# A change to a kernel

A Trainium2 kernel in raw Bass. Each change is traced through the code before it is run; then its result is given, and at the end why.

## The inputs

From the reference program:

~~~python
kernel_name = 'mk_rec_standalone_d1_rec_r8_666160'
_drawn_inputs = setup_inputs
def setup_inputs(seed: int=0):
    np.random.seed(seed)
    _w = jnp.asarray
    def _rec_inputs():
        import jax
        import jax.numpy as jnp
        _rk = jax.random.key(seed)
        r_x_ids = jax.random.randint(jax.random.fold_in(_rk, 1), (12500,), 0, 12500, jnp.int32)
        return r_x_ids
    r_x_ids = _rec_inputs()
    def _L0_rec_setup():
        import jax, jax.numpy as jnp
        import numpy as np
        N = 12500
        E = 400000
        D = 128
        NEG_SLOPE = 0.2
        def _spmm(row, col, vals, x):
            msg = vals[:, None] * x[col]
            return jax.ops.segment_sum(msg, row, num_segments=N)
        def _layer(x_prev, row, col, vals, W_a, b_a, W_b, b_b):
            h = _spmm(row, col, vals, x_prev)
            z = (h + x_prev) @ W_a.T + b_a + h * x_prev @ W_b.T + b_b
            return jnp.where(z >= 0, z, NEG_SLOPE * z)
        key = jax.random.key(seed)
        ks = jax.random.split(key, 16)
        x_ids = jnp.arange(N, dtype=jnp.int64) if jax.config.jax_enable_x64 else jnp.arange(N, dtype=jnp.int32)
        row = jax.random.randint(ks[0], (E,), 0, N)
        col = jax.random.randint(ks[1], (E,), 0, N)
        vals = jax.random.uniform(ks[2], (E,), dtype=jnp.float32)
        def xavier(k, shape):
            fan_in, fan_out = (shape[1], shape[0])
            limit = float(np.sqrt(6.0 / (fan_in + fan_out)))
            return jax.random.uniform(k, shape, jnp.float32, -limit, limit)
        emb = xavier(ks[3], (N, D))
        inp = {'x_ids': x_ids, 'row': row, 'col': col, 'vals': vals, 'emb': emb}
        names = ['W1_1', 'W1_2', 'W2_1', 'W2_2', 'W3_1', 'W3_2']
        for i, nm in enumerate(names):
            inp[nm] = xavier(ks[4 + i], (D, D))
            inp['b' + nm[1:]] = jnp.zeros((D,), jnp.float32)
        return inp
    _L0_rec_all = _L0_rec_setup()
    _L0_rec_in = {k: v for k, v in _L0_rec_all.items() if k in ('row', 'col', 'vals', 'emb', 'W1_1', 'b1_1', 'W1_2', 'b1_2', 'W2_1', 'b2_1', 'W2_2', 'b2_2', 'W3_1', 'b3_1', 'W3_2', 'b3_2')}
    del _L0_rec_all
    return {'r_x_ids': r_x_ids, 'L0_rec_row': _L0_rec_in['row'], 'L0_rec_col': _L0_rec_in['col'], 'L0_rec_vals': _L0_rec_in['vals'], 'L0_rec_emb': _L0_rec_in['emb'], 'L0_rec_W1_1': _L0_rec_in['W1_1'], 'L0_rec_b1_1': _L0_rec_in['b1_1'], 'L0_rec_W1_2': _L0_rec_in['W1_2'], 'L0_rec_b1_2': _L0_rec_in['b1_2'], 'L0_rec_W2_1': _L0_rec_in['W2_1'], 'L0_rec_b2_1': _L0_rec_in['b2_1'], 'L0_rec_W2_2': _L0_rec_in['W2_2'], 'L0_rec_b2_2': _L0_rec_in['b2_2'], 'L0_rec_W3_1': _L0_rec_in['W3_1'], 'L0_rec_b3_1': _L0_rec_in['b3_1'], 'L0_rec_W3_2': _L0_rec_in['W3_2'], 'L0_rec_b3_2': _L0_rec_in['b3_2']}
def setup_inputs(seed=0):
    import zlib
    import numpy as np
    out = dict(_drawn_inputs(seed))
    spreads = {'L0_rec_b1_1': (0.0, 0.1),
     'L0_rec_b1_2': (0.0, 0.1),
     'L0_rec_b2_1': (0.0, 0.1),
     'L0_rec_b2_2': (0.0, 0.1),
     'L0_rec_b3_1': (0.0, 2.0),
     'L0_rec_b3_2': (0.0, 2.0)}
    factors = {'L0_rec_W1_2': 64.0}
    for name, (base, spread) in spreads.items():
        noise = np.random.default_rng([zlib.crc32(name.encode()), seed]).standard_normal(out[name].shape)
        drawn = base * np.exp(spread * noise) if base else spread * noise
        out[name] = jnp.asarray(drawn.astype(out[name].dtype))
    for name, factor in factors.items():
        out[name] = (out[name] * factor).astype(out[name].dtype)
    return out
~~~

## The kernel

This version passes the check below. Parts that the changes do not touch are left out, as marked.

~~~python
from contextlib import ExitStack
import concourse.bass as bass
from concourse import mybir
F32 = mybir.dt.float32
BF16 = mybir.dt.bfloat16
I32 = mybir.dt.int32
ALU = mybir.AluOpType
ACT = mybir.ActivationFunctionType
AX = mybir.AxisListType
P = 128
N = 12500
E = 400000
D = 128
LAYERS = 3
SLOPE = 0.2
DMA = 16
BLK = 250
# ... lines 18 to 31 stand in the diff
SUMMED = 5
SR = 5
STR = 3
assert NB % SR == 0 and (NB + 1) % STR == 0
PAIRS = CHUNKS // 2
OHW = LANES * NB
TABW = -(-TILES // P)
TAB = TABW * P
RUN = 8
RUNS = 4
SLOTS = RUN * RUNS
assert LANES * P + NB * 2 * (RUN - 1) <= P * SLOTS
DUNROLL = 10
XNEW = 5
DUMP = TAB * P // RUN
# ... lines 47 to 50 left out
XG = 4
XGROUPS = N // (HALF * XG)
# ... lines 53 to 55 left out
assert NB % XGROUPS == 0 and (XR * HX) % SR == 0 and XR * XG <= RING * GRP and XGROUPS % XR == 0
ROUND = 12582912.0
def graph_layers(nc, ids, row, col, vals, emb, weights, biases, out):
    ctx = ExitStack()
    with ctx:
        def sb(name, shape, dt=F32):
            return ctx.enter_context(nc.sbuf_tensor(name, shape, dt))
        def sem(name):
            return ctx.enter_context(nc.semaphore(name))
# ... lines 65 to 78 stand in the diff
        stage = sb("stage", [P, 2, SLOTS, 2])
        sums = sb("sums", [P, 2, LANES // SUMMED - 1, NB], BF16)
        w_sb = sb("w_sb", [P, LAYERS, 2, D])
        bias = sb("bias", [P, 3, LAYERS])
        b_now = sb("b_now", [P, 1])
        w_now = sb("w_now", [P, 2, D])
        iota_w = sb("iota_w", [P, BLK])
# ... lines 86 to 92 stand in the diff
        before_f = sb("before_f", [P, P])
        ones_b = sb("ones_b", [P, P], BF16)
        ident_b = sb("ident_b", [P, P], BF16)
        before = sb("before", [P, P], BF16)
        ids_c = sb("ids_c", [N // HALF, HALF], I32)
# ... lines 98 to 105 stand in the diff
        raw_row = flat[:, 0:COLS].bitcast(I32)
        raw_col = flat[:, COLS:2 * COLS].bitcast(I32)
        raw_val = flat[:, 2 * COLS:3 * COLS]
        packed = flat[:, 0:COLS]
        hb = hT[:, :].bitcast(BF16)
        block_of = hb[:, 0:COLS]
        OP0 = (COLS + 1) // 2
        to_part = [hT[:, OP0 + q * OPW:OP0 + (q + 1) * OPW].rearrange("p (l m) -> p l m", m=P) for q in range(2)]
        QB0 = OP0 + 2 * OPW
        places = hb[0:2, 2 * QB0:2 * QB0 + CHUNKS * NB]
        W0 = QB0 + (CHUNKS * NB + 1) // 2
        assert W0 + 6 * D <= N
        w_raw = hT[:, W0:W0 + 6 * D].rearrange("p (w d) -> p w d", d=D)
        FLAGW = OPW // 2
        assert 2 * FLAGW >= COLS
        ohb = oh_tab[:, :].bitcast(BF16)
        in_block = [hb[:, 2 * (OP0 + k * FLAGW):2 * (OP0 + k * FLAGW) + COLS] for k in range(4)] + [ohb[:, 0:COLS]]
        STEP0 = 2 * (OP0 + OPW)
        STEPW = RUNS * P + 2 * CHUNKS
        run_step = [hb[0:CHUNKS, STEP0 + r * STEPW:STEP0 + r * STEPW + RUNS * P] for r in range(STR)]
        run_diag = [hb[0:CHUNKS, STEP0 + r * STEPW + RUNS * P:STEP0 + (r + 1) * STEPW].rearrange("c (h m) -> c h m", h=2)
# ... lines 127 to 143 stand in the diff
        biased = [sel[:, 5, :], sel[:, 6, :]]
# ... lines 145 to 151 stand in the diff
        const_ready = sem("const_ready")
        edges_in = sem("edges_in")
        ids_in = sem("ids_in")
        w_in = sem("w_in")
        zero_filled = sem("zero_filled")
        zeros_ready = sem("zeros_ready")
        dve_link = sem("dve_link")
# ... lines 159 to 190 left out
        turned = sem("turned")
        turned_kept = [sem(f"turned_kept{f}") for f in range(2)]
        col_ready = sem("col_ready")
# ... lines 194 to 202 left out
        idx_ready = sem("idx_ready")
        pool_groups = sem("pool_groups")
        act_copies = sem("act_copies")
        gathered = [sem(f"gathered{g}") for g in range(RING)]
        sel_ready = sem("sel_ready")
        part_ready = sem("part_ready")
        part_added = sem("part_added")
# ... lines 210 to 215 left out
        biased_ready = sem("biased_ready")
        rows_ready = sem("rows_ready")
        new_ready = sem("new_ready")
        new_turned = sem("new_turned")
        xT_ready = sem("xT_ready")
        stored = [sem(f"stored{r}") for r in range(XNEW)]
# ... lines 222 to 229 stand in the diff
            rows = recs[:, 2 * field, :].rearrange("p (t g) -> p g t", g=TABW)
            for m, (f, g0, g1) in enumerate(TURNS):
                if f == field:
                    eng.wait_ge(turned, m + 1)
                    copy(rows[:, g0:g1, :], ps[:, m % 8, 0:(g1 - g0) * P].rearrange("p (g t) -> p g t", t=P),
                         *how).then_inc(turned_kept[f], 1)
        def all_blocks(eng, step):
            for k in range(DUNROLL):
                step(0, k, k)
            with eng.Fori(1, NB // DUNROLL - 1) as i:
                for k in range(DUNROLL):
                    step(i, k, None)
            for k in range(DUNROLL):
                step(NB // DUNROLL - 1, k, NB - DUNROLL + k)
        def block_before(i, k):
            return (i, k - 1) if k else (i - 1, DUNROLL - 1)
        last_block = (NB // DUNROLL - 1, DUNROLL - 1)
        def columns(i, k):
# ... lines 248 to 253 stand in the diff
            g = nc.gpsimd
            g.memset(ident[:, :], 0.0).then_inc(const_ready, 1)
            g.memset(ones_f[:, :], 1.0).then_inc(const_ready, 1)
            g.memset(ones_b[:, :], 1.0).then_inc(const_ready, 1)
            pool.wait_ge(const_ready, 3)
            g.affine_select(out=before_f[:, :], in_=ones_f[:, :], compare_op=ALU.is_gt, fill=0.0,
                            base=0, pattern=[[1, P]], channel_multiplier=-1).then_inc(const_ready, 1)
            g.affine_select(out=ident[:, :], in_=ident[:, :], compare_op=ALU.not_equal, fill=1.0,
                            base=0, pattern=[[-1, P]], channel_multiplier=1).then_inc(const_ready, 1)
            g.affine_select(out=before[:, :], in_=ones_b[:, :], compare_op=ALU.is_gt, fill=0.0,
                            base=0, pattern=[[1, P]], channel_multiplier=-1).then_inc(const_ready, 1)
            g.iota(iota_p[:, :], pattern=[[1, P]], base=0, channel_multiplier=0,
                   allow_small_or_imprecise_dtypes=True).then_inc(const_ready, 1)
            g.iota(iota_run[:, :], pattern=[[1, RUNS * P]], base=0, channel_multiplier=0,
                   allow_small_or_imprecise_dtypes=True).then_inc(const_ready, 1)
            g.iota(iota_b[:, :], pattern=[[1, NB]], base=0, channel_multiplier=0,
                   allow_small_or_imprecise_dtypes=True).then_inc(const_ready, 1)
            g.iota(iota_w[:, :], pattern=[[1, BLK]], base=0, channel_multiplier=0,
# ... lines 272 to 278 stand in the diff
            pool.sem_inc(x0_kept, 1)
            pool.sem_inc(part_ready, READYCREDIT)
            pool.sem_inc(part_added, ADDCREDIT)
            def taken_up():
                pool.sem_inc(pool_groups, 1)
            with pool.Fori(0, XOUT) as j:
                for q in range(XR):
                    pool.wait_ge(x0_idx, j * XR + (q + 1))
                    taken_up()
                    for k in range(q * XG, q * XG + XG):
                        pool.indirect_dma_start(
                            out=xg[0:HALF, k, :], out_offset=None, in_=emb,
                            in_offset=bass.IndirectOffsetOnAxis(ap=idx[0:HALF, k:k + 1], axis=0),
                        ).then_inc(x0_got[q], DMA)
            pool.wait_ge(zero_filled, 4 * DMA)
            def scatter(i, q, first):
                pool.wait_ge(stage_ready, i * 2 + (q + 1))
                if not (first and q == 0):
                    pool.wait_ge(scattered[1 - q], i * (RUNS * DMA) + q * (RUNS * DMA))
                taken_up()
                for k in range(RUNS):
                    pool.indirect_dma_start(
                        out=sorted_edges,
                        out_offset=bass.IndirectOffsetOnAxis(ap=run_idx[:, q, k:k + 1], axis=0),
                        in_=stage[:, q, k * RUN:(k + 1) * RUN, :].rearrange("p c f -> p (c f)"), in_offset=None,
                        compute_op=ALU.add,
                    ).then_inc(scattered[q], DMA)
            def move_vals(i, q):
                n = i * 2 + q
                pool.wait_ge(in_slot_ready, n + 1)
                g.tensor_tensor(moved[q][:, :, 1, :], in_slot[q],
                                raw_val[:, bass.ds(n * LANES, LANES)][:, :, None].to_broadcast([P, LANES, SLOTS]),
                                ALU.mult).then_inc(vals_moved, 1)
# ... lines 312 to 316 left out
            with pool.Fori(1, PAIRS) as i:
                move_vals(i, 1)
                scatter(i, 0, False)
                move_vals(i + 1, 0)
                scatter(i, 1, False)
            scatter(PAIRS, 0, False)
# ... lines 323 to 340 stand in the diff
                        pool.wait_ge(z_ready, la * NB + i * DUNROLL + (k - 1))
                    g.tensor_tensor(prodT[k % 2], hT[:, columns(i, k)], xT[:, columns(i, k)], ALU.mult).then_inc(prod_ready, 1)
                all_blocks(pool, product)
                for r in range(XNEW):
                    pool.wait_ge(stored[r], la * STORES + STORES)
        @block.sync
        def _(sp):
            for k, src in enumerate((row, col, vals)):
                dst = (raw_row, raw_col, raw_val)[k]
                sp.dma_start(dst, src.rearrange("(p c) -> p c", p=P)).then_inc(edges_in, DMA)
            sp.dma_start(ids_c[:, :], ids.rearrange("(c r) -> c r", r=HALF)).then_inc(ids_in, DMA)
            for k, w in enumerate(weights):
                sp.dma_start(w_raw[:, k, :], w).then_inc(w_in, DMA)
            for k, b in enumerate(biases):
                sp.dma_start(bias[:, 1 + k % 2, k // 2:k // 2 + 1], b.rearrange("(d a) -> d a", a=1)).then_inc(w_in, DMA)
            sp.wait_ge(zeros_ready, 1)
            fill = sorted_edges.rearrange("(p t) c -> p (t c)", p=P)
            for k in range(4):
                sp.dma_start(fill[:, k * ZW:(k + 1) * ZW], zeros[:, 0:ZW]).then_inc(zero_filled, DMA)
            x0_out = out.rearrange("(n k r) f -> n r k f", k=XG, r=HALF)
            x0_now = x_now.rearrange("(n k r) f -> n r k f", k=XG, r=HALF)
            with sp.Fori(0, XOUT) as j:
                for q in range(XR):
                    sp.wait_ge(x0_got[q], j * (XG * DMA) + XG * DMA)
                    sp.dma_start(x0_out[bass.ds(j * XR + q, 1), :, :, 0:D].rearrange("a r k f -> (a r) k f"),
                                 xg[0:HALF, q * XG:q * XG + XG, :]).then_inc(x0_stored[q], DMA)
                    sp.dma_start(x0_now[bass.ds(j * XR + q, 1), :, :, :].rearrange("a r k f -> (a r) k f"),
                                 xg[0:HALF, q * XG:q * XG + XG, :]).then_inc(x0_stored[q], DMA)
            sp.wait_ge(places_ready, 1)
            for k in range(2):
                sp.dma_start(chunk_places[k, :].rearrange("(c b) -> c b", b=NB), places_hl[:, k, :]).then_inc(places_stored, DMA)
            sp.wait_ge(places_stored, 2 * DMA)
            sp.dma_start(places, chunk_places).then_inc(places_in, DMA)
            sp.wait_ge(tab_ready, 1)
            sp.dma_start(tile_offsets, tab_i[:, :]).then_inc(tab_stored, DMA)
            sp.wait_ge(tab_stored, DMA)
            sp.wait_ge(scattered[0], (PAIRS + 1) * RUNS * DMA)
            sp.wait_ge(scattered[1], PAIRS * RUNS * DMA)
            sp.dma_start(unsorted.rearrange("p g l f -> p (g l f)"),
                         sorted_edges[0:DUMP, :].rearrange("(p t) c -> p (t c)", p=P)).then_inc(recs_in, DMA)
            sp.dma_start(table, tile_offsets.rearrange("p t -> (p t)").rearrange("(a t) -> a t", a=1)).then_inc(tab_in, DMA)
            new_out = out.rearrange("(n h r) (l d) -> n l r h d", h=2, r=HALF, d=D)
            new_now = x_now.rearrange("(n h r) d -> n r h d", h=2, r=HALF)
            with sp.Fori(0, LAYERS) as la:
                with sp.Fori(0, NB // XNEW) as j:
                    for r in range(XNEW):
                        sp.wait_ge(rows_ready, la * NB + j * XNEW + (r + 1))
                        sp.dma_start(
                            new_out[bass.ds(j * XNEW + r, 1), bass.ds(la + 1, 1), :, :, :].rearrange("a b r h d -> (a b r) h d"),
                            x_new[r]).then_inc(stored[r], DMA)
                        sp.dma_start(new_now[bass.ds(j * XNEW + r, 1), :, :, :].rearrange("a r h d -> (a r) h d"),
                                     x_new[r]).then_inc(stored[r], DMA)
# ... lines 393 to 395 left out
        def _(act):
# ... lines 397 to 399 left out
            def x0_index(col0, q):
                s.activation(idx[0:HALF, q * XG:q * XG + XG], ids_t[:, col0], ACT.Copy).then_inc(x0_idx, 1)
            def x0_keep(n, count):
                act.wait_ge(x0_turned, count)
                s.activation(xT[:, bass.ds(n * (XG * HALF), XG * HALF)], ps[:, 3, 0:XG * HALF], ACT.Copy).then_inc(x0_kept, 1)
# ... lines 405 to 408 left out
            with act.Fori(0, XOUT - 1) as j:
                for q in range(XR):
                    x0_keep(j * XR + (q + 1), j * XR + (q + 2))
                    act.wait_ge(x0_stored[q], j * (2 * DMA) + 2 * DMA)
# ... lines 413 to 416 left out
            def stage_chunk(i, q, first):
                if not first:
                    act.wait_ge(scattered[q], i * (RUNS * DMA))
                s.activation(run_idx[:, q, :], run_tab[:, :, bass.ds(i * 2 + q, 1)].rearrange("p k a -> p (k a)"), ACT.Copy)
                act.wait_ge(ordered, i * 2 + (q + 1))
                s.activation(stage[:, q, :, :], ps[:, 6 + q, 0:2 * SLOTS].rearrange("p (f c) -> p c f", f=2),
                             ACT.Copy).then_inc(stage_ready, 1)
            def find_parts(i, q, first):
# ... lines 425 to 429 left out
                for k in range(ACTL):
                    last = s.activation(to_part[q][:, k, :], iota_p[:, :], ACT.Abs, bias=place[:, q, 2, k:k + 1], scale=-1.0)
                last.then_inc(parts_link, 1)
# ... lines 433 to 438 left out
            find_parts(1, 0, False)
            stage_chunk(0, 1, True)
            with act.Fori(1, PAIRS) as i:
                find_parts(i, 1, False)
                stage_chunk(i, 0, False)
                find_parts(i + 1, 0, False)
# ... lines 445 to 457 stand in the diff
                    s.activation(xT[:, columns(i, k)], newT[k % 2], ACT.Copy).then_inc(xT_ready, 1)
                def bias_step(i, k, b):
                    n = la * NB + i * DUNROLL + k
                    act.wait_ge(z_ready, n + 1)
                    if after(b, 2):
                        act.wait_ge(new_ready, n - 1)
                    if b == 0:
                        act.wait_ge(zconst_ready, la + 1)
                    s.activation(biased[k % 2], zps[k % 2], ACT.Identity, bias=b_now[:, 0:1]).then_inc(biased_ready, 1)
                    s.activation(hT[:, columns(i, k)], zero_blk, ACT.Copy).then_inc(blk_zeroed, 1)
# ... lines 468 to 472 left out
        def _(pe):
            t = nc.tensor
            pe.wait_ge(const_ready, CONSTS)
            pe.wait_ge(w_in, 4 * LAYERS * DMA)
            for k in range(2 * LAYERS):
                last = t.transpose(ps[:, 5 + k // 4, (k % 4) * D:(k % 4 + 1) * D], w_raw[:, k, :], ident[:, :])
            last.then_inc(w_turned, 1)
            pe.wait_ge(ids_float, 1)
            t.transpose(ps[0:HALF, 7, 0:N // HALF], ids_f[:, :], ident[0:N // HALF, 0:N // HALF]).then_inc(ids_turned, 1)
            def hist(b, r):
                pe.wait_ge(onehot_ready, b + 1)
                for k in range(LANES):
                    last = t.matmul(acc[:, bass.ds(b, 1)], in_block[r].rearrange("p (c l) -> p l c", l=LANES)[:, k, :],
                                    ones_b[:, 0:1], start=k == 0, stop=k == LANES - 1)
                last.then_inc(hist_done, 1)
            with pe.Fori(0, XOUT) as j:
                for q in range(XR):
                    for r in range(q * HX, (q + 1) * HX):
                        hist(j * (XR * HX) + r, r % SR)
                    pe.wait_ge(x0_got[q], j * (XG * DMA) + XG * DMA)
                    pe.wait_ge(x0_kept, j * XR + (q + 1))
                    for k in range(XG):
                        last = t.transpose(ps[:, 3, k * HALF:(k + 1) * HALF], xg[0:HALF, q * XG + k, :], ident[0:HALF, 0:HALF])
                    last.then_inc(x0_turned, 1)
# ... lines 497 to 504 left out
            with pe.Fori(0, (NB + 1) // STR) as j:
                for r in range(STR):
                    pe.wait_ge(steps_ready, j * STR + (r + 1))
                    for k in range(RUNS):
                        for h in range(2):
                            last = t.matmul(ps[:, 7, k * CHUNKS:(k + 1) * CHUNKS],
                                            run_step[r].rearrange("c (p k) -> c k p", k=RUNS)[:, k, :],
                                            run_diag[r][:, h, :], start=False, stop=True, skip_group_check=True)
                    last.then_inc(steps_used, 1)
            pe.wait_ge(places_in, DMA)
            pe.wait_ge(x0_kept, XGROUPS + 1)
            def rank(i, q, first):
# ... lines 517 to 523 left out
                for a, lanes in LANE_BANKS:
# ... lines 525 to 530 left out
                    for src in range(l0, l1 - 1):
                        end = (src // SUMMED + 1) * SUMMED
                        if src + 1 < end:
                            last = mm(a, src + 1, end, ones_b[:, :], spread(oh[:, q, src, :], end - src - 1),
                                      start=False, stop=src == l1 - 2)
                last.then_inc(rank_ready, 1)
            def order(i, q, first):
# ... lines 538 to 543 left out
                for k in range(LANES):
                    last = t.matmul(ps[:, 6 + q, 0:2 * SLOTS], to_part[q][:, k, :],
                                    moved[q][:, k, :, :].rearrange("p f c -> p (f c)"), start=k == 0, stop=k == LANES - 1)
                last.then_inc(ordered, 1)
# ... lines 548 to 552 left out
            with pe.Fori(1, PAIRS - 1) as i:
# ... lines 554 to 559 left out
            order(PAIRS, 0, False)
            pe.wait_ge(recs_in, DMA)
            for m, (f, g0, g1) in enumerate(TURNS):
                if m >= 8:
                    pe.wait_ge(turned_kept[f], (m - 8) // 2 + 1)
                for k in range(g0, g1):
                    last = t.transpose(ps[:, m % 8, (k - g0) * P:(k - g0 + 1) * P], unsorted[:, k, :, f], ident[:, :])
# ... lines 567 to 581 stand in the diff
                        last = t.transpose(tps[k % 2][:, h, :], newT[k % 2][:, h * HALF:(h + 1) * HALF], ident[:, :])
                    last.then_inc(new_turned, 1)
                pe.wait_ge(w_now_ready, la + 1)
                def dense(i, k, b):
                    n = la * NB + i * DUNROLL + k
                    pe.wait_ge(sum_ready, n + 1)
# ... lines 588 to 598 left out
                pe.wait_ge(new_ready, la * NB + NB)
                pe.wait_ge(rows_ready, la * NB + (NB - 2))
                turn(*last_block)
        @block.vector
        def _(dve):
            v = nc.vector
            links = [0]
            def link(ins):
                links[0] += 1
                ins.then_inc(dve_link, 1)
                dve.wait_ge(dve_link, links[0])
            v.memset(zeros, 0.0).then_inc(zeros_ready, 1)
            dve.wait_ge(ids_in, DMA)
            v.tensor_copy(ids_f[:, :], ids_c[:, :]).then_inc(ids_float, 1)
            dve.wait_ge(ids_turned, 1)
            v.tensor_copy(ids_t[:, :], ps[0:HALF, 7, 0:N // HALF]).then_inc(ids_ready, 1)
            dve.wait_ge(edges_in, 3 * DMA)
            exact = hT[:, OP0:OP0 + COLS]
            link(v.tensor_scalar(exact, raw_row, -(BLK - 1) / 2, 1.0 / BLK, ALU.add, ALU.mult))
            link(v.tensor_scalar(block_of, exact, ROUND, -ROUND, ALU.add, ALU.add))
            link(v.scalar_tensor_tensor(packed, block_of, -float(BLK), raw_row, ALU.mult, ALU.add))
            v.scalar_tensor_tensor(packed, raw_col, PACK, packed, ALU.mult, ALU.add).then_inc(packed_ready, 1)
            dve.wait_ge(const_ready, CONSTS)
            with dve.Fori(0, NB // SR) as j:
                for r in range(SR):
                    dve.wait_ge(hist_done, j * SR + (r + 1))
                    v.tensor_scalar(in_block[r], block_of, iota_b[:, bass.ds(j * SR + r, 1)], None,
                                    ALU.is_equal).then_inc(onehot_ready, 1)
            def one_hot(it, r):
                return v.tensor_tensor(oh[:, r, :, :],
                                       block_of[:, bass.ds(it * LANES, LANES)][:, :, None].to_broadcast([P, LANES, NB]),
                                       iota_b[:, None, :].to_broadcast([P, LANES, NB]), ALU.is_equal)
            dve.wait_ge(w_turned, 1)
            wf = w_sb[:, :, :, :].rearrange("p l k d -> p (l k d)")
            v.tensor_copy(ident_b[:, :], ident[:, :])
# ... lines 634 to 651 stand in the diff
            link(v.tensor_tensor(of["at"], of["phase"], of["count"], ALU.add))
            link(v.tensor_scalar(of["before_"], of["at"], (RUN - 1) / 2, 1.0 / RUN, ALU.add, ALU.mult))
            link(v.tensor_scalar(of["n_runs"], of["before_"], ROUND, -ROUND, ALU.add, ALU.add))
            link(v.tensor_tensor_scan(of["end_run"], of["ones"], of["n_runs"], 0.0, ALU.mult, ALU.add))
            link(v.tensor_tensor(of["start_run"], of["end_run"], of["n_runs"], ALU.subtract))
            link(v.scalar_tensor_tensor(of["at"], of["start_run"], float(RUN), of["phase"], ALU.mult, ALU.add))
            link(v.tensor_scalar(of["before_"], of["at"], -(QHI - 1) / 2, 1.0 / QHI, ALU.add, ALU.mult))
            link(v.tensor_scalar(of["cursor"], of["before_"], ROUND, -ROUND, ALU.add, ALU.add))
            v.tensor_scalar(places_hl[:, 0, :], of["cursor"], QHI, None, ALU.mult)
            v.scalar_tensor_tensor(places_hl[:, 1, :], of["cursor"], -QHI, of["at"],
                                   ALU.mult, ALU.add).then_inc(places_ready, 1)
            link(v.tensor_tensor(of["shift"], of["run0"], of["start_run"], ALU.subtract))
            step_at = small[0:CHUNKS, names.index("start_run"), :]
            step_by = small[0:CHUNKS, names.index("sum_"), :]
            v.tensor_copy(step_at[:, NB:NB + 1], of["end_run"][:, NB - 1:NB])
            v.tensor_copy(step_by[:, 0:1], of["shift"][:, 0:1])
            v.tensor_tensor(step_by[:, 1:NB], of["shift"][:, 1:NB], of["shift"][:, 0:NB - 1], ALU.subtract)
            link(v.tensor_scalar(step_by[:, NB:NB + 1], of["shift"][:, NB - 1:NB], -1.0, float(DUMP), ALU.mult, ALU.add))
            high = small[0:CHUNKS, names.index("by_high"), :]
            low = small[0:CHUNKS, names.index("by_low"), :]
            link(v.tensor_scalar(low, step_by, -(PACK - 1) / 2, 1.0 / PACK, ALU.add, ALU.mult))
            link(v.tensor_scalar(high, low, ROUND, -ROUND, ALU.add, ALU.add))
            link(v.tensor_scalar(high, high, PACK, None, ALU.mult))
            link(v.tensor_tensor(low, step_by, high, ALU.subtract))
            with dve.Fori(0, (NB + 1) // STR) as j:
                for r in range(STR):
                    at = bass.ds(j * STR + r, 1)
                    dve.wait_ge(steps_used, j * STR + (r + 1))
                    v.tensor_scalar(run_step[r], iota_run[0:CHUNKS, :], step_at[:, at], None, ALU.is_ge)
# ... lines 681 to 689 stand in the diff
            v.tensor_tensor(run_tab[:, :, :], ps[:, 7, 0:RUNS * CHUNKS].rearrange("p (k c) -> p k c", k=RUNS),
                            iota_pk[:, :, None].to_broadcast([P, RUNS, CHUNKS]), ALU.add).then_inc(run_tab_ready, 1)
            def one_hot_sums(n, q):
                dve.wait_ge(sum_link, n + 1)
                with nc.allow_low_precision(reason="counts up to SUMMED are exact"):
                    v.tensor_reduce(sums[:, q, :, :],
                                    oh[:, q, 0:LANES - SUMMED, :].rearrange("p (g l) b -> p g b l", l=SUMMED),
                                    AX.X, ALU.add).then_inc(onehot2_ready, 1)
            def chunk(i, q, first, more):
                n = i * 2 + q
                dve.wait_ge(rank_ready, n + 1)
                v.tensor_tensor(ranked[:, 0:2 * BANKL * NB].rearrange("p (a x) -> p a x", a=2),
                                ps[:, 3 * q:3 * q + 2, 0:BANKL * NB],
                                oh[:, q, 0:2 * BANKL, :].rearrange("p (a l) b -> p a (l b)", a=2), ALU.mult)
                v.tensor_tensor(ranked[:, 2 * BANKL * NB:OHW], ps[:, 3 * q + 2, 0:(LANES - 2 * BANKL) * NB],
                                oh[:, q, 2 * BANKL:LANES, :].rearrange("p l b -> p (l b)"), ALU.mult).then_inc(rank_read, 1)
# ... lines 706 to 708 left out
                at, raised, part_of, slot = [place[:, q, k, :] for k in range(4)]
                v.tensor_reduce(at, ranked.rearrange("p (l b) -> p l b", b=NB), AX.X, ALU.add).then_inc(at_link, 1)
# ... lines 711 to 713 left out
                v.tensor_scalar(raised, at, -(SLOTS - 1) / 2, 1.0 / SLOTS, ALU.add, ALU.mult).then_inc(raised_link, 1)
# ... lines 715 to 717 left out
                v.tensor_scalar(part_of, raised, ROUND, -ROUND, ALU.add, ALU.add).then_inc(part_found, 1)
                dve.wait_ge(part_found, n + 1)
                v.scalar_tensor_tensor(slot, part_of, -float(SLOTS), at, ALU.mult, ALU.add).then_inc(slot_link, 1)
# ... lines 721 to 723 left out
                v.tensor_tensor(in_slot[q], slot[:, :, None].to_broadcast([P, LANES, SLOTS]),
                                iota_p[:, None, 0:SLOTS].to_broadcast([P, LANES, SLOTS]), ALU.is_equal).then_inc(in_slot_ready, 1)
# ... lines 726 to 728 left out
                v.tensor_tensor(moved[q][:, :, 0, :], in_slot[q],
                                packed[:, bass.ds(n * LANES, LANES)][:, :, None].to_broadcast([P, LANES, SLOTS]),
                                ALU.mult).then_inc(moved_ready, 1)
            dve.wait_ge(zero_filled, 4 * DMA)
            dve.wait_ge(x0_kept, XGROUPS + 1)
            for q in range(XR):
                dve.wait_ge(x0_stored[q], XOUT * 2 * DMA)
# ... lines 736 to 740 left out
            with dve.Fori(1, PAIRS - 1) as i:
# ... lines 742 to 745 left out
            chunk(PAIRS, 0, False, False)
            keep_turned(dve, v.tensor_copy, 0)
            dve.wait_ge(turned_kept[0], len(TURNS) // 2)
            link(v.tensor_scalar(recs[:, 1, :], recs[:, 0, :], -(PACK - 1) / 2, 1.0 / PACK, ALU.add, ALU.mult))
            link(v.tensor_scalar(recs[:, 1, :], recs[:, 1, :], ROUND, -ROUND, ALU.add, ALU.add))
            row_in = hT[:, 0:TAB]
# ... lines 752 to 791 stand in the diff
                        dve.wait_ge(z_ready, la * NB + i * DUNROLL + (k - 1))
                    v.tensor_tensor(sumT[k % 2], hT[:, columns(i, k)], xT[:, columns(i, k)], ALU.add).then_inc(sum_ready, 1)
                def keep_rows(i, k, b):
                    dve.wait_ge(new_turned, la * NB + i * DUNROLL + (k + 1))
                    if after(b, XNEW):
                        dve.wait_ge(stored[k % XNEW], la * STORES + i * (DUNROLL // XNEW * 2 * DMA) + k // XNEW * 2 * DMA)
                    v.tensor_copy(x_new[k % XNEW], tps[k % 2]).then_inc(rows_ready, 1)
                def leaky(i, k, b):
                    n = la * NB + i * DUNROLL + k
# ... lines 801 to 807 left out
                    v.scalar_tensor_tensor(newT[k % 2], biased[k % 2], SLOPE, biased[k % 2], ALU.mult, ALU.max).then_inc(new_ready, 1)
# ... lines 809 to 813 left out
                dve.wait_ge(blk_zeroed, la * NB + NB)
                dve.wait_ge(xT_ready, la * NB + NB)
# ... lines 816 to 831 left out
~~~

## The check

Each version is built for the chip and then run in the instruction-level simulator with its race detector on. The run must end, and the outputs must be finite and agree with the reference within bounds. A version can fail by a data race, a semaphore race, a deadlock, NaN or inf, wrong values, a read of memory that it has not written, or a refusal by the build. The simulator fills memory that was never written with NaN and refuses most reads of bytes that still belong to an earlier tile.

## Change 1, to the kernel above

~~~diff
--- before.py
+++ after.py
@@ -18,14 +18,19 @@
 NB = N // BLK
 HALF = BLK // 2
 COLS = E // P
-GRP = 5
-RING = 6
-STEP = GRP * RING
-TILES = -(-(COLS + NB) // STEP) * STEP
-STEPS = TILES // STEP
-GROUPS = TILES // GRP
-IDXR = 2 * RING
-assert GROUPS % IDXR == 0
+GRP = 3
+GE = GRP * P
+RING = 7
+LAP = 2 * RING
+SELS = 2
+GROUPS = -(-(E // GE + NB) // LAP) * LAP
+LAPS = GROUPS // LAP
+HALVES = GROUPS // RING
+TILES = GROUPS * GRP
+HT = RING * GRP
+GTW = -(-GROUPS // P)
+GTAB = GTW * P
+assert GTAB >= GROUPS and E // GE + NB <= GROUPS
 LANES = 25
 CHUNKS = COLS // LANES
 BANKL = 10
@@ -65,14 +70,15 @@
         sorted_edges = nc.dram_tensor("sorted_edges", [DUMP + RUNS * P, RUN * 2], F32, kind="Internal").ap()
         chunk_places = nc.dram_tensor("chunk_places", [2, CHUNKS * NB], BF16, kind="Internal").ap()
         x_now = nc.dram_tensor("x_now", [N, D], F32, kind="Internal").ap()
-        tile_offsets = nc.dram_tensor("tile_offsets", [P, TAB // P], I32, kind="Internal").ap()
+        tile_offsets = nc.dram_tensor("tile_offsets", [P, GTW], I32, kind="Internal").ap()
         hT = sb("hT", [P, N])
         xT = sb("xT", [P, N])
         recs = sb("recs", [P, 3, TAB])
         xg = sb("xg", [P, RING * GRP, D])
-        sel = sb("sel", [P, 2 * GRP, BLK])
+        sel = sb("sel", [P, 10, BLK])
+        rv = sb("rv", [P, 2, 2, HT])
         oh_tab = sb("oh_tab", [P, TAB])
-        idx = sb("idx", [P, IDXR * GRP], I32)
+        idx = sb("idx", [P, 2 * HT], I32)
         run_idx = sb("run_idx", [P, 2, RUNS], I32)
         run_tab = sb("run_tab", [P, RUNS, CHUNKS])
         place = sb("place", [P, 2, 4, LANES])
@@ -86,7 +92,7 @@
         iota_b = sb("iota_b", [P, NB])
         iota_p = sb("iota_p", [P, P])
         iota_run = sb("iota_run", [P, RUNS * P])
-        iota_t = sb("iota_t", [P, TAB // P])
+        iota_t = sb("iota_t", [P, GTW])
         iota_pk = sb("iota_pk", [P, RUNS])
         ident = sb("ident", [P, P])
         ones_f = sb("ones_f", [P, P])
@@ -98,8 +104,8 @@
         ids_f = sb("ids_f", [N // HALF, HALF])
         ids_t = sb("ids_t", [HALF, N // HALF])
         small = sb("small", [P, 16, NB + 1])
-        tab_f = sb("tab_f", [P, TAB // P])
-        tab_i = sb("tab_i", [P, TAB // P], I32)
+        tab_f = sb("tab_f", [P, GTW])
+        tab_i = sb("tab_i", [P, GTW], I32)
         places_hl = sb("places_hl", [CHUNKS, 2, NB], BF16)
         ps = ctx.enter_context(nc.psum_tensor("ps", [P, 8, 512], F32))
         flat = recs[:, :, :].rearrange("p c t -> p (c t)")
@@ -127,17 +133,18 @@
                     for r in range(STR)]
         assert STR * STEPW <= 2 * OPW
         unsorted = hT[:, 0:TABW * P * 2].rearrange("p (g l f) -> p g l f", l=P, f=2)
-        ranked = xg[:, :, :].rearrange("p s d -> p (s d)")[:, RING * GRP * D - OHW:RING * GRP * D]
         zeros = sel[:, :, :].rearrange("p s w -> p (s w)")
         ZW = (DUMP + RUNS * P) * RUN * 2 // P // 4
-        assert ZW <= 2 * GRP * BLK
+        assert ZW <= 10 * BLK
         oh = ohb[:, 0:2 * OHW].rearrange("p (r l b) -> p r l b", r=2, b=NB)
         SLOTW = LANES * SLOTS
-        in_slot = [oh_tab[:, OHW + q * SLOTW:OHW + (q + 1) * SLOTW].rearrange("p (l c) -> p l c", c=SLOTS) for q in range(2)]
-        assert OHW + 2 * SLOTW <= TAB
+        in_slot = [m.rearrange("p (l c) -> p l c", c=SLOTS)
+                   for m in (oh_tab[:, OHW:OHW + SLOTW], zeros[:, 2 * SLOTW:3 * SLOTW])]
+        ranked = oh_tab[:, OHW + SLOTW:2 * OHW + SLOTW]
+        assert 2 * OHW + SLOTW <= TAB and 3 * SLOTW <= 10 * BLK
         moved = [m[:, 0:2 * SLOTW].rearrange("p (l f c) -> p l f c", f=2, c=SLOTS)
                  for m in (zeros, xg[:, :, :].rearrange("p s d -> p (s d)"))]
-        table = oh_tab[0:1, :].bitcast(I32)
+        table = oh_tab[0:1, 0:GTAB].bitcast(I32)
         sumT = [sel[:, 0, :], sel[:, 1, :]]
         prodT = [sel[:, 2, :], sel[:, 3, :]]
         zero_blk = sel[:, 4, :]
@@ -145,7 +152,7 @@
         newT = [sel[:, 7, :], sel[:, 8, :]]
         x_new = [xg[0:HALF, 2 * r:2 * r + 2, :] for r in range(XNEW)]
         acc = ps[0:CHUNKS, 2, 0:NB]
-        part = [ps[:, 3 * g + k // 2, BLK * (k % 2):BLK * (k % 2 + 1)] for g in range(2) for k in range(GRP)]
+        part = [ps[:, n % RING, BLK * (n // RING):BLK * (n // RING + 1)] for n in range(LAP)]
         zps = [ps[:, q, 0:BLK] for q in range(2)]
         tps = [ps[0:HALF, 2 + q, 0:2 * D].rearrange("p (h d) -> p h d", h=2) for q in range(2)]
         LANE_BANKS = [(0, BANKL), (1, BANKL), (2, LANES - 2 * BANKL)]
@@ -222,8 +229,8 @@
         CONSTS = 12
         HISTCREDIT = SR
         STEPCREDIT = STR
-        READYCREDIT = IDXR
-        ADDCREDIT = 2 * GRP
+        READYCREDIT = LAP
+        ADDCREDIT = LAP
         STORES = NB // XNEW * 2 * DMA
         TURNS = [(f, g0, min(g0 + 4, TABW)) for g0 in range(0, TABW, 4) for f in range(2)]
         def keep_turned(eng, copy, field, *how):
@@ -248,6 +255,8 @@
             return bass.ds(i * (DUNROLL * BLK) + k * BLK, BLK)
         def after(b, k):
             return b is None or b >= k
+        def sel_of(n, k):
+            return sel[:, n % SELS * GRP + k, :]
         block = ctx.enter_context(nc.Block())
         @block.gpsimd
         def _(pool):
@@ -272,7 +281,7 @@
                    allow_small_or_imprecise_dtypes=True).then_inc(const_ready, 1)
             g.iota(iota_pk[:, :], pattern=[[1, RUNS]], base=0, channel_multiplier=RUNS,
                    allow_small_or_imprecise_dtypes=True).then_inc(const_ready, 1)
-            g.iota(iota_t[:, :], pattern=[[1, TAB // P]], base=0, channel_multiplier=TAB // P,
+            g.iota(iota_t[:, :], pattern=[[1, GTW]], base=0, channel_multiplier=GTW,
                    allow_small_or_imprecise_dtypes=True).then_inc(const_ready, 1)
             pool.sem_inc(hist_done, HISTCREDIT)
             pool.sem_inc(steps_used, STEPCREDIT)
@@ -323,18 +332,19 @@
             for q in range(XR):
                 pool.wait_ge(x0_stored[q], XOUT * 2 * DMA)
             with pool.Fori(0, LAYERS) as la:
-                with pool.Fori(0, GROUPS // IDXR) as i:
-                    for n in range(IDXR):
+                with pool.Fori(0, LAPS) as i:
+                    for n in range(LAP):
                         gr = n % RING
-                        pool.wait_ge(idx_ready, la * GROUPS + i * IDXR + (n + 1))
-                        pool.wait_ge(part_ready, la * GROUPS + i * IDXR + (IDXR - RING + n + 1))
+                        if gr == 0:
+                            pool.wait_ge(idx_ready, la * HALVES + i * 2 + (n // RING + 1))
+                        pool.wait_ge(part_ready, la * GROUPS + i * LAP + (READYCREDIT - RING + n + 1))
                         taken_up()
                         for k in range(GRP):
                             pool.indirect_dma_start(
                                 out=xg[:, gr * GRP + k, :], out_offset=None, in_=x_now,
                                 in_offset=bass.IndirectOffsetOnAxis(ap=idx[:, n * GRP + k:n * GRP + k + 1], axis=0),
                             ).then_inc(gathered[gr], DMA)
-                pool.wait_ge(part_added, ADDCREDIT + la * TILES + TILES)
+                pool.wait_ge(part_added, ADDCREDIT + la * GROUPS + GROUPS)
                 pool.wait_ge(part_ready, READYCREDIT + la * GROUPS + GROUPS)
                 def product(i, k, b):
                     if after(b, 2):
@@ -445,13 +455,15 @@
                 stage_chunk(i, 1, False)
             stage_chunk(PAIRS, 0, False)
             keep_turned(act, s.activation, 1, ACT.Copy)
-            act.wait_ge(col_ready, 1)
+            act.wait_ge(col_ready, 2)
+            act.wait_ge(turned_kept[1], len(TURNS) // 2)
             with act.Fori(0, LAYERS) as la:
-                with act.Fori(0, GROUPS // IDXR) as i:
-                    for gr in range(IDXR):
-                        act.wait_ge(part_ready, la * GROUPS + i * IDXR + (gr + 1))
-                        s.activation(idx[:, gr * GRP:gr * GRP + GRP], recs[:, 0, bass.ds(i * (IDXR * GRP) + gr * GRP, GRP)],
-                                     ACT.Copy).then_inc(idx_ready, 1)
+                with act.Fori(0, LAPS) as i:
+                    for h in range(2):
+                        act.wait_ge(part_ready, la * GROUPS + i * LAP + (READYCREDIT + (h - 1) * RING))
+                        at = bass.ds(i * (2 * HT) + h * HT, HT)
+                        s.activation(idx[:, h * HT:(h + 1) * HT], recs[:, 0, at], ACT.Copy)
+                        s.activation(rv[:, h, :, :], recs[:, 1:3, at], ACT.Copy).then_inc(idx_ready, 1)
                 def keep_new(i, k):
                     act.wait_ge(new_ready, la * NB + i * DUNROLL + (k + 1))
                     act.sem_inc(act_copies, 1)
@@ -567,15 +579,15 @@
                 last.then_inc(turned, 1)
             pe.wait_ge(w_ready, 1)
             with pe.Fori(0, LAYERS) as la:
-                with pe.Fori(0, STEPS) as i:
-                    for gr in range(RING):
-                        n = la * GROUPS + i * RING
-                        pe.wait_ge(gathered[gr], la * (STEPS * GRP * DMA) + i * (GRP * DMA) + GRP * DMA)
-                        pe.wait_ge(sel_ready, n + (gr + 1))
-                        pe.wait_ge(part_added, la * TILES + i * STEP + (gr + 1) * GRP)
+                with pe.Fori(0, LAPS) as i:
+                    for n in range(LAP):
+                        gr = n % RING
+                        group = la * GROUPS + i * LAP
+                        pe.wait_ge(gathered[gr], la * (HALVES * GRP * DMA) + i * (2 * GRP * DMA) + (n // RING + 1) * GRP * DMA)
+                        pe.wait_ge(sel_ready, group + (n + 1))
+                        pe.wait_ge(part_added, group + (n + 1))
                         for k in range(GRP):
-                            last = t.matmul(part[(gr % 2) * GRP + k], xg[:, gr * GRP + k, :],
-                                            sel[:, (gr % 2) * GRP + k, :], start=True, stop=True)
+                            last = t.matmul(part[n], xg[:, gr * GRP + k, :], sel_of(n, k), start=k == 0, stop=k == GRP - 1)
                         last.then_inc(part_ready, 1)
                 def turn(i, k):
                     for h in range(2):
@@ -634,18 +646,18 @@
             v.tensor_copy(wf[:, 0:4 * D], ps[:, 5, 0:4 * D])
             v.tensor_copy(wf[:, 4 * D:6 * D], ps[:, 6, 0:2 * D])
             v.tensor_tensor(bias[:, 0, :], bias[:, 1, :], bias[:, 2, :], ALU.add).then_inc(w_ready, 1)
-            names = "count sum_ before_ n_tiles end_tile ones cursor run0 phase n_runs end_run start_run at shift by_high by_low".split()
+            names = "count sum_ before_ n_groups end_group ones cursor run0 phase n_runs end_run start_run at shift by_high by_low".split()
             of = {name: small[0:CHUNKS, k, 0:NB] for k, name in enumerate(names)}
             whole = {name: small[:, k, 0:NB] for k, name in enumerate(names)}
             dve.wait_ge(hist_done, NB + HISTCREDIT)
             v.memset(whole["ones"], 1.0)
             v.tensor_copy(of["count"], acc).then_inc(counts_ready, 1)
             dve.wait_ge(sums_ready, 1)
-            link(v.tensor_scalar(whole["sum_"], ps[:, 4, 0:NB], (P - 1) / 2, 1.0 / P, ALU.add, ALU.mult))
-            link(v.tensor_scalar(whole["n_tiles"], whole["sum_"], ROUND, -ROUND, ALU.add, ALU.add))
-            link(v.tensor_tensor_scan(whole["end_tile"], whole["ones"], whole["n_tiles"], 0.0, ALU.mult, ALU.add))
-            link(v.tensor_tensor(whole["at"], whole["end_tile"], whole["n_tiles"], ALU.subtract))
-            link(v.scalar_tensor_tensor(of["cursor"], of["at"], float(P), ps[0:CHUNKS, 5, 0:NB], ALU.mult, ALU.add))
+            link(v.tensor_scalar(whole["sum_"], ps[:, 4, 0:NB], (GE - 1) / 2, 1.0 / GE, ALU.add, ALU.mult))
+            link(v.tensor_scalar(whole["n_groups"], whole["sum_"], ROUND, -ROUND, ALU.add, ALU.add))
+            link(v.tensor_tensor_scan(whole["end_group"], whole["ones"], whole["n_groups"], 0.0, ALU.mult, ALU.add))
+            link(v.tensor_tensor(whole["at"], whole["end_group"], whole["n_groups"], ALU.subtract))
+            link(v.scalar_tensor_tensor(of["cursor"], of["at"], float(GE), ps[0:CHUNKS, 5, 0:NB], ALU.mult, ALU.add))
             link(v.tensor_scalar(of["before_"], of["cursor"], -(RUN - 1) / 2, 1.0 / RUN, ALU.add, ALU.mult))
             link(v.tensor_scalar(of["run0"], of["before_"], ROUND, -ROUND, ALU.add, ALU.add))
             link(v.scalar_tensor_tensor(of["phase"], of["run0"], -float(RUN), of["cursor"], ALU.mult, ALU.add))
@@ -681,9 +693,9 @@
                     for h, height in enumerate((high, low)):
                         last = v.tensor_scalar(run_diag[r][:, h, :], ident_b[0:CHUNKS, 0:CHUNKS], height[:, at], None, ALU.mult)
                     last.then_inc(steps_ready, 1)
-            big = ranked.rearrange("p (t b) -> p t b", b=NB)
-            link(v.tensor_tensor(big, iota_t[:, :, None].to_broadcast([P, TABW, NB]),
-                                 whole["end_tile"][:, None, :].to_broadcast([P, TABW, NB]), ALU.is_ge))
+            big = ranked[:, 0:GTW * NB].rearrange("p (t b) -> p t b", b=NB)
+            link(v.tensor_tensor(big, iota_t[:, :, None].to_broadcast([P, GTW, NB]),
+                                 whole["end_group"][:, None, :].to_broadcast([P, GTW, NB]), ALU.is_ge))
             link(v.tensor_reduce(tab_f[:, :], big, AX.X, ALU.add))
             v.tensor_scalar(tab_i[:, :], tab_f[:, :], float(NB - 1), float(BLK), ALU.min, ALU.mult).then_inc(tab_ready, 1)
             dve.wait_ge(steps_used, NB + 1 + STEPCREDIT)
@@ -752,40 +764,41 @@
             link(v.scalar_tensor_tensor(row_in, recs[:, 1, :], -PACK, recs[:, 0, :], ALU.mult, ALU.add))
             v.tensor_copy(recs[:, 0, :], recs[:, 1, :]).then_inc(col_ready, 1)
             dve.wait_ge(col_ready, 1)
-            link(v.tensor_copy(recs[:, 1, :], row_in))
+            v.tensor_copy(recs[:, 1, :], row_in).then_inc(col_ready, 1)
+            dve.wait_ge(col_ready, 2)
             dve.wait_ge(turned_kept[1], len(TURNS) // 2)
             link(v.memset(hT[:, :], 0.0))
             dve.wait_ge(tab_in, DMA)
             with dve.Fori(0, LAYERS) as la:
                 v.tensor_copy(b_now[:, :], bias[:, 0, bass.ds(la, 1)])
                 v.tensor_copy(w_now[:, :, :], w_sb[:, bass.ds(la, 1), :, :].rearrange("p a k d -> p (a k) d")).then_inc(w_now_ready, 1)
-                def select(t0, gr, k):
-                    slot = (gr % 2) * GRP + k
-                    at = bass.ds(t0 + (gr * GRP + k), 1)
-                    return v.tensor_scalar(sel[:, slot, :], iota_w[:, :], recs[:, 1, at], recs[:, 2, at],
-                                           ALU.is_equal, ALU.mult)
-                def step(t0, i, last_step):
-                    for gr in range(RING):
-                        _, offs = nc.values_load_multi_w_load_instructions(
-                            table[0:1, bass.ds(t0 + gr * GRP, GRP)], engines=[mybir.EngineType.DVE],
-                            min_val=0, max_val=N - BLK, skip_runtime_bounds_check_because="the table holds offsets of blocks")
-                        dve.wait_ge(part_ready, la * GROUPS + i * RING + (READYCREDIT + gr + 1))
-                        for k in range(GRP):
-                            dve.wait_ge(part_added, la * TILES + i * STEP + (ADDCREDIT + gr * GRP + k))
-                            blk = hT[:, bass.ds(offs[k], BLK)]
-                            v.tensor_tensor(blk, blk, part[(gr % 2) * GRP + k], ALU.add).then_inc(part_added, 1)
-                            if not (last_step and gr >= RING - 2):
-                                built = select(t0, gr + 2, k)
-                                if k == GRP - 1:
-                                    built.then_inc(sel_ready, 1)
-                for gr in range(2):
+                def select(n):
                     for k in range(GRP):
-                        built = select(0, gr, k)
+                        h, at = n // RING, n % RING * GRP + k
+                        built = v.tensor_scalar(sel_of(n, k), iota_w[:, :], rv[:, h, 0, at:at + 1], rv[:, h, 1, at:at + 1],
+                                                ALU.is_equal, ALU.mult)
                     built.then_inc(sel_ready, 1)
-                with dve.Fori(0, STEPS - 1) as i:
-                    step(i * STEP, i, False)
-                step((STEPS - 1) * STEP, STEPS - 1, True)
-                dve.wait_ge(part_added, la * TILES + (ADDCREDIT + TILES))
+                def step(i, last_lap):
+                    for n in range(LAP):
+                        if n % RING == 0:
+                            _, offs = nc.values_load_multi_w_load_instructions(
+                                table[0:1, bass.ds(i * LAP + n, RING)], engines=[mybir.EngineType.DVE],
+                                min_val=0, max_val=N - BLK, skip_runtime_bounds_check_because="the table holds offsets of blocks")
+                        dve.wait_ge(part_ready, la * GROUPS + i * LAP + (READYCREDIT + n + 1))
+                        dve.wait_ge(part_added, la * GROUPS + i * LAP + (ADDCREDIT + n))
+                        blk = hT[:, bass.ds(offs[n % RING], BLK)]
+                        v.tensor_tensor(blk, blk, part[n], ALU.add).then_inc(part_added, 1)
+                        if not (last_lap and n >= LAP - SELS):
+                            if (n + SELS) % RING == 0:
+                                dve.wait_ge(idx_ready, la * HALVES + i * 2 + ((n + SELS) // RING + 1))
+                            select((n + SELS) % LAP)
+                dve.wait_ge(idx_ready, la * HALVES + 1)
+                for n in range(SELS):
+                    select(n)
+                with dve.Fori(0, LAPS - 1) as i:
+                    step(i, False)
+                step(LAPS - 1, True)
+                dve.wait_ge(part_added, la * GROUPS + (ADDCREDIT + GROUPS))
                 v.memset(zero_blk, 0.0).then_inc(zconst_ready, 1)
                 def make_sum(i, k, b):
                     if after(b, 2):
~~~

### Trace

1. Hunks in order.
 - Constants: GRP=3, GE=384, RING=7, LAP=14, SELS=2. E//GE+NB = 1041+50 = 1091, so GROUPS=1092, LAPS=78, HALVES=156, TILES=3276, HT=21, GTW=9, GTAB=1152. TABW goes 25 to 26, TAB to 3328, DUMP to 53248.
 - Buffers: `tile_offsets`, `iota_t`, `tab_f`, `tab_i` are 9 wide; `sel` stays 10 slots; `rv` is new; `idx` is 42 wide; `xg` has 21 slots.
 - Aliases: `ranked` moves to `oh_tab`, `in_slot[1]` to `sel`, and `table` shrinks.
 - `part`: 14 halves in banks 0-6. Credits READYCREDIT and ADDCREDIT are 14.
 - Pool, ACT, PE and DVE layer loops: waits per group or per half lap; `col_ready` reaches 2; DVE's table arithmetic counts groups.

2. Capacity and rounding. The sum of ceil(c/384) over 50 blocks is at most floor((400000+50*383)/384) = 1091, so 1092 groups hold it. `sum_` is (c+191.5)/384: c=384m gives m+0.4987 and rounds to m; c=384m+1 gives m+0.5013 and rounds up. The margin 0.0013 is far above fp32 error at values near 25. `cursor` is `at*GE` plus the chunk prefix, below 2^24, and 384 is a multiple of RUN, so each block starts on a run boundary.

3. Sorted store. `ZW` = (53248+512)*16/128/4 = 1680, inside 2500 and exact. DUMP+511 = 53759 is the last row. The read-back gives each partition 416*16 = 6656 floats = `TABW*P*2`, within hT's 12500. After the turns, recs column p*26+g is tile p*26+g, so group n owns columns 3n to 3n+2. TURNS has 7 starts times 2 fields = 14, as before; the last covers two tiles. The run steps split DUMP by PACK, whose value is left out; it changed only from 51200 to 53248.

4. Do the new aliases overlap? OHW=1250, SLOTW=800. In `oh_tab`: `oh` 0:1250, `in_slot[0]` 1250:2050, `ranked` 2050:3300, limit 3328. In `sel`: `moved[0]` 0:1600, `in_slot[1]` 1600:2400. The zero fill reads `zeros` 0:1680, overlapping `in_slot[1]` by 80 columns. DVE runs `dve.wait_ge(zero_filled, 4 * DMA)` before its chunks, and the semaphore's full count means the reads are finished. `big` takes 2050:2500 after the histogram flags, which end at column 1563. Its read by `tensor_reduce` and the reduce itself are linked, so chunk 0 cannot overwrite it early. `ranked` keeps a single buffer as it did in xg.

5. xg and idx for the x0 phase. XR's line is left out; XGROUPS=25, so the printed assertion `XGROUPS % XR == 0` leaves XR of 1, 5 or 25. The old limit XR*XG <= 30 excludes 25. With 5 the use is 20 slots of 21 and 20 idx columns of 42. `x_new` uses 10 slots. Space closes too: xg shrinks by 4608 bytes per partition, while recs, oh_tab and rv grow by 1536+512+336.

6. Table. `iota_t` gives 9p+t; `tab_i` counts ends not above it, clipped to 49, times 250. Both DMAs carry 1152 numbers in (p t) order, matching `table`. A load takes 7 entries at i*14+n; the last starts at 77*14+7 = 1085 and ends at 1091. The offsets for n use `offs[n % RING]`, loaded at n=0 and n=7. Fourteen values per body replace thirty.

7. Who writes recs before ACT copies it? Fields 0 and 1 are DVE's, closed by `col_ready` 2, whose second increment sits on the copy of `row_in`. Field 2 is ACT's own `keep_turned`, closed by its wait for 7. The idx copy carries no increment and the following rv copy does. Can the gather see a partial idx? The Trainium skill page on PSUM states that the ScalarE queue is strict FIFO, but issue order alone is not a completion claim. The unchanged `to_part` loop likewise signals several ACT writes through its final one, within the kernel that passes; the covered instruction is the earlier and smaller of two same-engine writes. This gives no printed failure, and remains a small residual.

8. ACT reuse of idx and rv halves. Lap i, h=0 waits part_ready >= 14i+7. Minus the credit of 14, PE has finished 14i-7 groups: all of lap i-1's first half. h=1 needs 14i finished groups: the rest of that lap. PE waited on `gathered` and `sel_ready`, so both the DMA's idx reads and DVE's rv reads are over. At lap 0 the thresholds 7 and 14 are met by the credit alone; at lap 77 they are 546+539 = 1085 and 1092.

9. Pool ring. For n, part_ready must reach 14i+8+n, so group G-7, the previous owner of slot `gr`, is done. The idx waits are 2i+1 at n=0 and 2i+2 at n=7. Each group adds 48 to one `gathered`; PE's target is i*96+48 or i*96+96, and 156*48 per layer. The next group on that semaphore is not issued until PE consumed this one, so no two groups share an in-flight count.

10. Selects. Slots n%2 hold 3 columns: 0-5. `select(n+2)` overwrites group n's slots after DVE's wait part_ready >= 14i+14+n+1, hence after matmul n. The wrap is even, so parity holds. Waits at n=5 and n=12 ask for halves 2i+2 and 2i+3. Count: 2 + 77*14 + 12 = 1092, equal to PE's demand. At n=12 ACT needs 14i+7 groups finished and PE has finished 14i+13, so no cycle appears.

11. PSUM: groups G and G-7 share a bank. PE's own wait `part_added, group + (n + 1)` only proves G-14 was added. Can PE write G while DVE reads G-7? PE also waits sel_ready >= G+1. That select follows add G-2 in DVE's program, and add G-2 waited for ADDCREDIT + (G-2), so adds through G-3 are complete. G-7 is included. Thus the bank collision that the Trainium skill's PSUM page warns of is excluded. For group 7, select 7 is preceded by add 5, whose wait proves adds 0-4; group 0 is out of bank 0.

12. Accumulation. `start=k == 0` clears the bank's bits, as the same PSUM page says, but three matmuls of one group run consecutively and the other half is already consumed. 500 columns fit 512. Adds into hT are chained by `part_added`: add G needs G adds done, so neighbouring groups of one block do not lose updates.

13. Layer edges. DVE waits 14+la*1092+1092 before `zero_blk` overwrites slot 4. Pool waits the same and part_ready before prodT overwrites slots 2-3. Next layer's selects follow DVE's waits on `blk_zeroed` and `xT_ready`. The first turn banks were evacuated, since selects follow both `turned_kept` waits. DVE waits for the new layer's idx_ready; ACT's part_ready threshold is already satisfied then.

14. The riskiest new access is the write to `part[n]` beside its bank mate, closed by `pe.wait_ge(sel_ready, group + (n + 1))` through the adds ahead of that select. Counts, capacity and aliases close as well. Residual risk lies in left-out lines and the unsignalled idx copy; the forecast is a pass.

Verdict before the run: it passes the check (chance of passing: 83 in 100).

### Result

The version passed the check. It also gave the right result on a Trainium2 chip.

## Why change 1 passed

A near version failed with a data race:

~~~text
RaceCondition: Single-core race (core 0)
READ(recs) without proper synchronization with prior op WRITE(recs) which is Activation instruction #2804, but this READ is only synchronized with Activation instructions through #2803.
Prior Instruction I-1248 : ACT Activation wait:S[turned]>=8 out=[dt.float32@recs_set+6668:[[9984, 128], [1, 4], [26, 128]]] in=[dt.float32@ps_set+3584:[[4096, 128], [1, 512]], 0, 1, 0] func=ActivationFunctionType.Copy  update:S[turned_kept1]++1
[cut]
~~~

From that version to this one:

~~~diff
--- before.py
+++ after.py
@@ -23,5 +23,5 @@
 RING = 7
 LAP = 2 * RING
-SELS = 3
+SELS = 2
 GROUPS = -(-(E // GE + NB) // LAP) * LAP
 LAPS = GROUPS // LAP
@@ -456,5 +456,6 @@
             stage_chunk(PAIRS, 0, False)
             keep_turned(act, s.activation, 1, ACT.Copy)
-            act.wait_ge(col_ready, 1)
+            act.wait_ge(col_ready, 2)
+            act.wait_ge(turned_kept[1], len(TURNS) // 2)
             with act.Fori(0, LAYERS) as la:
                 with act.Fori(0, LAPS) as i:
@@ -764,5 +765,6 @@
             v.tensor_copy(recs[:, 0, :], recs[:, 1, :]).then_inc(col_ready, 1)
             dve.wait_ge(col_ready, 1)
-            link(v.tensor_copy(recs[:, 1, :], row_in))
+            v.tensor_copy(recs[:, 1, :], row_in).then_inc(col_ready, 1)
+            dve.wait_ge(col_ready, 2)
             dve.wait_ge(turned_kept[1], len(TURNS) // 2)
             link(v.memset(hT[:, :], 0.0))
~~~

The easiest place to break is ACT's new read `recs[:, 1:3, at]`. Before the change ACT read only `recs[:, 0, ...]`, so `act.wait_ge(col_ready, 1)` sufficed; DVE read field 2 itself after its own `turned_kept[1]` wait. Now ACT also reads field 1, written by DVE's copy of `row_in`, and field 2, written by its own `keep_turned`. `act.wait_ge(col_ready, 2)` and `act.wait_ge(turned_kept[1], len(TURNS) // 2)`, that is 7, cover both.

The near version had only `col_ready` 1. Its message names an ACT write with `wait:S[turned]>=8` at offset 6668 = 2*3328+12: field 2, turn m=7, `g` from 12 to 15. PE's waits `(m - 8) // 2 + 1` cover only the first three ACT turns (m=1, 3, 5), so m=7 is the first uncovered one, as "through #2803" says of #2804. The printed part of the message does not name the reader, but of the printed reads after `keep_turned` only the copy into `rv` takes field 2. The rule comes from the message: a read on the same engine still needs the writer's completion. The missing wait for field 1 would likely have been a second race (not run). The near version's `SELS = 3` is a further fault that this message does not report: 14 is not a multiple of 3, so the select for the next lap's n=0, issued after add 11, would overwrite slots 0 to 2 while they hold the columns of n=12, whose matmuls no wait has covered (not run). With `SELS = 2` the wrap is even, as step 10 says.

PSUM bank reuse holds because select G follows add G-2, whose wait proves adds through G-3.

The trace in hindsight. The forecast was right. Step 7 decided it: it names both writers of the newly read fields and both waits, `col_ready` 2 and 7 for `turned_kept[1]`. Steps 8 to 11 recount correctly (1085 and 1092; 1092 selects; adds through G-3). Step 14 ranked the PSUM bank mate as riskiest, while the near version broke at `recs`. The pass settles step 7's doubt about the unsignalled idx copy for the simulator, and the chip run gave right values. Step 3 left PACK open and step 5 bounded XR without its line; both rested on left-out lines, and the pass settles them for these inputs.

To carry over. When a copy is widened to read further fields of a buffer, list each field's writer and check a completion wait on the reading engine for each one, including writes which that same engine issued earlier.
